# Last batch's final head group and output chunk: transposes moved from DMA to TensorE, splitting shared between ScalarE and VectorE

A Trainium2 kernel in raw Bass, reviewed for correctness before it was run.

## The reference

~~~python
import numpy as np
import jax
import jax.numpy as jnp
def _softmax(x, axis=-1):
    return jax.nn.softmax(x, axis=axis)
def _gelu(x):
    return jax.nn.gelu(x, approximate=True)
def _silu(x):
    return jax.nn.silu(x)
def _sigmoid(x):
    return jax.nn.sigmoid(x)
def _layernorm(x, axis=-1, eps=1e-05):
    m = jnp.mean(x, axis=axis, keepdims=True)
    v = jnp.var(x, axis=axis, keepdims=True)
    return (x - m) / jnp.sqrt(v + eps)
def _scatter_add(tgt, idx, src, axis=0):
    return tgt.at[idx].add(src)
def _segment_sum(src, seg, n):
    return jax.ops.segment_sum(src, seg, n)
kernel_name = 'mk_adj_preln_d1_adj_r2_9347f2'
def setup_inputs(seed: int=0):
    np.random.seed(seed)
    _w = jnp.asarray
    def _rec_inputs():
        import jax
        import jax.numpy as jnp
        _gk = jax.random.key(seed)
        x = 7.22e-05 + 1 * jax.random.normal(jax.random.fold_in(_gk, 1), (32, 256, 512), jnp.float32)
        _a = jax.random.bernoulli(jax.random.fold_in(_gk, 2), 0.0078125, (32, 256, 256))
        _a = jnp.logical_or(_a, jnp.swapaxes(_a, -1, -2))
        _a = jnp.logical_or(_a, jnp.eye(256, dtype=bool))
        _af = _a.astype(jnp.float32)
        _af = _af * jax.random.uniform(jax.random.fold_in(_gk, 3), (32, 256, 256), jnp.float32, 0.05, 4.42607)
        adj = _af
        return (x, adj)
    x, adj = _rec_inputs()
    def _L0_gnn_setup():
        import jax, jax.numpy as jnp
        import numpy as np
        NUM_HEADS = 16
        key = jax.random.key(seed)
        ks = jax.random.split(key, 7)
        B, N, D = (16, 256, 512)
        return {'x': jax.random.normal(ks[0], (B, N, D), dtype=jnp.float32), 'spatial_encoding': jax.random.normal(ks[1], (B, N, N), dtype=jnp.float32), 'edge_encoding': jax.random.normal(ks[2], (B, N, N), dtype=jnp.float32), 'Wq': jax.random.normal(ks[3], (D, D), dtype=jnp.float32) * D ** (-0.5), 'Wk': jax.random.normal(ks[4], (D, D), dtype=jnp.float32) * D ** (-0.5), 'Wv': jax.random.normal(ks[5], (D, D), dtype=jnp.float32) * D ** (-0.5), 'Wo': jax.random.normal(ks[6], (D, D), dtype=jnp.float32) * D ** (-0.5)}
    _L0_gnn_all = _L0_gnn_setup()
    _L0_gnn_in = {k: v for k, v in _L0_gnn_all.items() if k in ('Wq', 'Wk', 'Wv', 'Wo')}
    del _L0_gnn_all
    return {'x': x, 'adj': adj, 'L0_gnn_Wq': _L0_gnn_in['Wq'], 'L0_gnn_Wk': _L0_gnn_in['Wk'], 'L0_gnn_Wv': _L0_gnn_in['Wv'], 'L0_gnn_Wo': _L0_gnn_in['Wo']}
def reference(x, adj, L0_gnn_Wq, L0_gnn_Wk, L0_gnn_Wv, L0_gnn_Wo):
    import jax
    import jax.numpy as jnp
    def _L0_gnn_ref(x, spatial_encoding, edge_encoding, Wq, Wk, Wv, Wo):
        import jax, jax.numpy as jnp
        import numpy as np
        NUM_HEADS = 16
        B, N, D = x.shape
        H = NUM_HEADS
        hd = D // H
        scale = D ** (-0.5)
        def split_heads(t):
            return t.reshape(B, N, H, hd).transpose(0, 2, 1, 3)
        q = split_heads(x @ Wq.T)
        k = split_heads(x @ Wk.T)
        v = split_heads(x @ Wv.T)
        bias = (spatial_encoding + edge_encoding)[:, None]
        a = jnp.einsum('bhnd,bhmd->bhnm', q, k) * scale + bias
        row_nonzero = jnp.any(a != 0, axis=-1, keepdims=True)
        a = jnp.where(row_nonzero, a, -jnp.inf)
        p = jax.nn.softmax(a, axis=-1)
        p = jnp.where(jnp.isnan(p), 0.0, p)
        o = jnp.einsum('bhnm,bhmd->bhnd', p, v)
        o = o.transpose(0, 2, 1, 3).reshape(B, N, D)
        return o @ Wo.T
    h = jnp.maximum(_layernorm(x, axis=-1), 0.0)
    x = x + _L0_gnn_ref(h, adj, adj, L0_gnn_Wq, L0_gnn_Wk, L0_gnn_Wv, L0_gnn_Wo)
    return x
_drawn_inputs = setup_inputs
def setup_inputs(seed=0):
    import zlib
    import numpy as np
    out = dict(_drawn_inputs(seed))
    spreads = {}
    factors = {'L0_gnn_Wq': 3.433, 'L0_gnn_Wk': 3.386}
    for name, (base, spread) in spreads.items():
        noise = np.random.default_rng([zlib.crc32(name.encode()), seed]).standard_normal(out[name].shape)
        drawn = base * np.exp(spread * noise) if base else spread * noise
        out[name] = jnp.asarray(drawn.astype(out[name].dtype))
    for name, factor in factors.items():
        out[name] = (out[name] * factor).astype(out[name].dtype)
    return out
~~~

## The kernel before

This version passed the check below.

Parts that the change does not touch are left out, as marked.

~~~python
import concourse.bass as bass
from concourse import mybir
from contextlib import ExitStack
F32 = mybir.dt.float32
F16 = mybir.dt.float16
I32 = mybir.dt.int32
ACT = mybir.ActivationFunctionType
ALU = mybir.AluOpType
AX = mybir.AxisListType
NB, N, D, H = 32, 256, 512, 16
HD = D // H
P = 128
NU = N // P
NC = D // P
HC = P // HD
EPS = 1e-5
H_UP = 10
W_UP = 14
DOWN = 2.0 ** -19
UP = H_UP + W_UP - 19
K_UP = 16.0 * D ** -0.5
K_SUM_DOWN = 1.0 / N
Y_C = ()
YJ = HC - 1
X_BEFORE = [sum(not (c in Y_C and j == YJ) for c in range(NC) for j in range(HC) if HC * c + j < h) for h in range(H + 1)]
X_HEADS = X_BEFORE[H]
X_RING = 5
JOBS = ("q01", "q23", "k01", "k23", "v0", "v1", "o0", "o1")
NJ = len(JOBS)
class Slot:
    def __init__(self, i, off, prev, cur, nxt):
        self.i, self.off = i, off
        self.prev, self.cur, self.nxt = prev, cur, nxt
# ... lines 34 to 44 left out
def emit(nc, x_d, adj_d, wq_d, wk_d, wv_d, wo_d, out_d):
# ... lines 46 to 49 left out
    with ctx:
        def sb(name, shape, dt=F32):
            return ctx.enter_context(nc.sbuf_tensor(name, shape, dt))
        def sem(name):
            return ctx.enter_context(nc.semaphore(name))
# ... lines 55 to 91 left out
        logits = sb("logits", [P, 4, NU, N])
        probs = sb("probs", [P, 4, NU, N])
        row_min = sb("row_min", [P, 2, NU, H])
        row_sum = sb("row_sum", [P, 2, NU, H])
# ... lines 96 to 99 left out
        norm_t = sb("norm_t", [P, N])
        o_norm = sb("o_norm", [P, 2, N])
        p16 = sb("p16", [P, 2, HC, 2, NU * N], F16)
        pt16 = sb("pt16", [P, 2, HC, 4 * NU, P], F16)
        o_hi = sb("o_hi", [P, 2, NC, N], F16)
        o_lo = sb("o_lo", [P, 2, NC, N], F16)
        ps = ctx.enter_context(nc.psum_tensor("ps", [P, 8, 512], F32))
        S_BANK, PV_BANK, PJ_BANK, AUX_BANK = 0, 4, 5, 7
        W_BANKS, TOP_COL = 4, P
        w_in = [sem(f"w_in{w}") for w in range(4)]
        x_in = [sem(f"x_in{i}") for i in range(X_RING)]
        adj_in = [sem(f"adj_in{i}") for i in range(2)]
        out_done = [sem(f"out_done{i}") for i in range(2)]
        consts_set = sem("consts_set")
        ident_set = sem("ident_set")
        consts_dve = sem("consts_dve")
        w_max_found = sem("w_max_found")
        ones_set = sem("ones_set")
        w_row_turned = sem("w_row_turned")
        w_row_max_found = sem("w_row_max_found")
        w_top_found = sem("w_top_found")
        scale_step = sem("scale_step")
        scales_ready = sem("scales_ready")
        wt_ready = sem("wt_ready")
        wt_hi_taken = sem("wt_hi_taken")
        wt_taken = sem("wt_taken")
# ... lines 126 to 138 left out
        scores_ready = sem("scores_ready")
        logits_ready = sem("logits_ready")
        probs_ready = sem("probs_ready")
        pv_done = sem("pv_done")
        p_hi = sem("p_hi")
        p_split = sem("p_split")
# ... lines 145 to 148 left out
        norm_ready = sem("norm_ready")
        norm_turned = sem("norm_turned")
        norm_taken = sem("norm_taken")
        o_ready = sem("o_ready")
        o_hi_ready = sem("o_hi_ready")
        o_split = sem("o_split")
        def need(eng, s, value):
            if isinstance(value, int) and value <= 0:
                return
            eng.wait_ge(s, value)
        def by_dma(h):
            return h % HC != YJ or h // HC not in Y_C
        def x_count(b, h):
            return X_HEADS * b + X_BEFORE[h]
        def turns_of(b, c, k):
            cs = [x for x in range(NC) if x % 2 == c % 2 and by_dma(HC * x + k)]
            return len(cs) * b + len([x for x in cs if x < c])
        AUX_USES = [("h", 0, 0), ("h", 0, 1)]
        for b in range(-1, NB + 1):
            slot_uses = [(0, ("y", b - 1, NC - 1)), (4, ("y", b, 0)), (8, ("y", b, 1)), (12, ("y", b, 2)),
                         (13, ("row", b + 1))]
            slot_uses += [(9, ("h", b + 2, 0)), (12, ("h", b + 2, 1))] if b < 0 else \
                         [(5, ("h", b + 2, 0)), (9, ("h", b + 2, 1))]
            for at, key in sorted(slot_uses):
                if 0 <= key[1] < NB and not (key[0] == "y" and key[2] not in Y_C):
                    AUX_USES.append(key)
        AUX_NO = {key: n for n, key in enumerate(AUX_USES)}
# ... lines 176 to 183 left out
        def full_step(t, j):
            if t.nxt:
                return 3 if j == 5 and not t.prev else 1
            return {6: 7, 7: 1}[j]
        def taken_step(t, j):
# ... lines 189 to 193 left out
        def head(t, s):
            d = s // H
            return (d, s % H) if t.has(d) else (None, None)
        def group(t, c):
            d = c // NC
            return (d, c % NC) if t.has(d) else (None, None)
        def residuals(t, s):
            if not t.nxt and s in (10, 12):
                return [(t.batch(-1), (s - 10) // 2)]
            if t.nxt and t.prev and s == 14:
# ... lines 204 to 215 left out
        WO_STEP = 11
        def job_at(t, s):
            if t.first and s >= H // 2:
                return s // 2 - 2 if s >= 12 else None
            if not t.nxt:
                return s // 2 + 2 if s in range(8, 12) else None
            return s // 2
        def v_steps(t):
# ... lines 224 to 226 left out
        def pair(i):
            a = Slot(i, 1, True, True, True)
            return a, Slot(i, 2, True, True, True)
        last = Slot(0, NB - 1, True, True, False)
        tail = Slot(0, NB, True, False, False)
        LOOPS = (NB - 2) // 2
        def run(eng, slot):
            slot(first)
            slot(second)
            for i in range(LOOPS):
                for t in pair(i):
                    slot(t)
            slot(last)
            slot(tail)
        block = ctx.enter_context(nc.Block())
        @block.sync
        def _(sp):
            def load_w(w, w_d):
                sp.dma_start(w_nat[:, w], w_d.rearrange("(o p) k -> p o k", p=P)).then_inc(w_in[w], 16)
            sp.dma_start(xs[:, 0], xv[0]).then_inc(x_in[0], 16)
            load_w(0, wq_d)
            load_w(1, wk_d)
            load_w(2, wv_d)
            sp.dma_start(xs[:, 1], xv[1]).then_inc(x_in[1], 16)
            sp.dma_start(adj_raw[:, 0], av[0]).then_inc(adj_in[0], 16)
            load_w(3, wo_d)
            def turn(t, s):
                d, h = head(t, s)
                if d is None or not by_dma(h):
                    return
                c, k = h // HC, h % HC
                sp.wait_ge(p_split, x_count(t.batch(d), h) + 1)
                need(sp, pv_done, NC * t.batch(d) + (c - 1))
                sp.dma_start_transpose(pt16[:, c % 2, k], p16[:, c % 2, k].rearrange("p l n -> p (l n)"))\
                  .then_inc(pt16_in[c % 2][k], 16)
            def slot(t):
                for s in range(H):
                    turn(t, s - 1)
                    if s == 0 and later(t, 2):
                        need(sp, adj_scaled, t.batch(1))
                        need(sp, adj_checked, t.batch(1))
# ... lines 268 to 276 left out
            for i in range(2):
                sp.wait_ge(out_done[i], 16 * NU * (NB // 2))
        @block.gpsimd
        def _(pool):
            g = nc.gpsimd
            g.memset(ident[:], 0.0).then_inc(consts_set, 1)
            g.memset(minus_half[:], -0.5).then_inc(consts_set, 1)
            pool.wait_ge(consts_set, 2)
            g.affine_select(out=ident[:], in_=ident[:], compare_op=ALU.not_equal, fill=1.0, base=0,
                            pattern=[[-1, P]], channel_multiplier=1).then_inc(ident_set, 1)
            pool.wait_ge(ident_set, 1)
# ... lines 288 to 293 left out
                    pool.wait_ge(aux_full, aux_after("h", t.batch(1), 1))
                for u in range(NU):
                    g.tensor_scalar(xn[:, u, :], xs[:, t.batch(d) % X_RING, u, :], neg_mean[:, u:u + 1],
                                    rstd[:, u:u + 1], ALU.add, ALU.mult).then_inc(xn_ready, 1)
            layernorm(first, 1)
            def scale_adj(t):
                pool.wait_ge(adj_in[t.par(1)], 16 * t.half(1) + 16)
                need(pool, logits_ready, NU * H * t.batch(0))
                g.tensor_scalar(adj_s[:, t.par(1)], adj_raw[:, t.par(1)], adj_scale[:, 0:1], 1.0,
                                ALU.mult, ALU.mult).then_inc(adj_scaled, 1)
            def split_probs(t, s):
                d, h = head(t, s)
                if d is None or not by_dma(h):
                    return
                c, k = h // HC, h % HC
                pool.wait_ge(p_hi, x_count(t.batch(d), h) + 1)
                g.tensor_tensor(p16[:, c % 2, k, 1], probs[:, h % 4].rearrange("p u n -> p (u n)"),
                                p16[:, c % 2, k, 0], ALU.subtract).then_inc(p_split, 1)
            def spread_norm(t, d, c):
                pool.wait_ge(norm_step, 2 * (NC * t.batch(d) + c) + 2)
                need(pool, norm_turned, NC * t.batch(d) + (c - 1))
                wide = [P, NU, HC, HD]
                g.tensor_tensor(norm[:, c % 2].rearrange("p u (j d) -> p u j d", j=HC),
                                recip[:].unsqueeze(3).broadcast_to(wide), some[:].unsqueeze(3).broadcast_to(wide),
                                ALU.mult).then_inc(norm_ready, 1)
            def take_o(t, d, c):
                pool.wait_ge(o_ready, NC * t.batch(d) + (c + 1))
                if c == 0:
                    pool.wait_ge(pj_full, NJ * t.batch(d) + NJ)
                g.tensor_scalar(o_hi[:, t.par(d), c, :], o_norm[:, c % 2], 1.0, 1.0, ALU.mult, ALU.mult)\
                 .then_inc(o_hi_ready, 1)
                pool.wait_ge(o_hi_ready, NC * t.batch(d) + (c + 1))
                g.tensor_tensor(o_lo[:, t.par(d), c, :], o_norm[:, c % 2], o_hi[:, t.par(d), c, :],
                                ALU.subtract).then_inc(o_split, 1)
            def slot(t):
                if t.first:
                    pool.wait_ge(scales_ready, 2)
                for s in range(H):
                    if s == 0 and t.prev:
                        spread_norm(t, -1, NC - 1)
                    if s % 4 == 0 and s >= 4 and t.cur:
                        spread_norm(t, 0, s // 4 - 1)
                    if s in (3, 7) and t.prev:
                        take_o(t, -1, NC - 2 + s // 4)
                    if s in (11, 15) and t.cur:
                        take_o(t, 0, s // 4 - 2)
                    split_probs(t, s)
                    if s == 3 and later(t, 2):
                        layernorm(t, 2)
                    if s == 7 and t.nxt:
                        scale_adj(t)
                    if s == 11 and t.nxt:
                        pool.wait_ge(pj_hi, 4 * t.batch(1) + 4)
                        g.tensor_tensor(k_diag[:], k_sum[:].unsqueeze(2).broadcast_to([P, NC, HC]),
                                        head_mask[:].unsqueeze(1).broadcast_to([P, NC, HC]), ALU.mult)\
# ... lines 349 to 351 left out
        def _(act):
            a = nc.scalar
            def take_weights(w):
                act.wait_ge(scales_ready, w + 1)
                for kc in range(NC):
                    take_weight(w, kc, kc % W_BANKS)
            def take_weight(w, kc, bank):
                act.wait_ge(wt_ready, NC * w + kc + 1)
                a.activation(w_hi[:, w, kc, :], ps[:, bank, :], ACT.Copy, scale=w_scale[:, w:w + 1])\
                 .then_inc(wt_hi_taken, 1)
            def take_h(t, d, k, full):
                act.wait_ge(aux_full, full)
                a.activation(ht_hi[:, t.par(d), 2 * k:2 * k + 2, :],
                             ps[:, AUX_BANK, :].rearrange("p (c n) -> p c n", c=2), ACT.Relu)\
# ... lines 366 to 370 left out
            def exp_rows(t, s):
                d, h = head(t, s)
                if d is None:
                    return
                b, g = t.batch(d), h - HC
                if g < 0:
                    b, g = b - 1, g + H
                if b >= 0 and by_dma(g):
                    act.wait_ge(p_split, x_count(b, g) + 1)
                elif b >= 0:
                    act.wait_ge(aux_full, aux_after("y", b, g // HC))
                for u in range(NU):
                    act.wait_ge(logits_ready, NU * H * t.batch(d) + (NU * h + u + 1))
                    e = a.activation(probs[:, h % 4, u, :], logits[:, h % 4, u, :], ACT.Exp,
                                     bias=row_min[:, t.par(d), u, h:h + 1], scale=-1.0,
                                     accum_out=row_sum[:, t.par(d), u, h:h + 1])
                e.then_inc(probs_ready, 1)
            def round_probs(t, s):
                d, h = head(t, s)
                if d is None or not by_dma(h):
                    return
                c, k = h // HC, h % HC
                act.wait_ge(probs_ready, H * t.batch(d) + (h + 1))
                need(act, pt16_in[c % 2][k], 16 * turns_of(t.batch(d), c, k))
                a.activation(p16[:, c % 2, k, 0], probs[:, h % 4].rearrange("p u n -> p (u n)"), ACT.Copy)\
                 .then_inc(p_hi, 1)
            def take_q(t, g):
                act.wait_ge(pj_full, pj_full_at(t, g))
                if g == 0:
                    need(act, scores_ready, NC * t.batch(0))
                    if not t.first:
                        act.wait_ge(aux_full, aux_after("row", t.batch(0)))
                a.activation(q_hi[:, t.par(1), 2 * g:2 * g + 2, :],
                             ps[:, PJ_BANK + g, :].rearrange("p (c n) -> p c n", c=2), ACT.Copy,
                             scale=-DOWN).then_inc(pj_hi, 1)
            def take_k(t, g):
                act.wait_ge(pj_full, pj_full_at(t, 2 + g))
                for c in range(2):
                    e = a.activation(k_hi[:, t.par(1), 2 * g + c, :], ps[:, PJ_BANK + g, N * c:N * c + N], ACT.Copy,
                                     scale=DOWN, accum_out=k_sum[:, 2 * g + c:2 * g + c + 1])
                e.then_inc(pj_hi, 1)
            def take_v(t, d, u):
                act.wait_ge(pj_full, NJ * t.batch(d) + (5 + u))
                if u == 0:
                    need(act, pv_done, NC * t.batch(d - 1))
                a.activation(v_hi[:, t.par(d), u, :], ps[:, PJ_BANK + u, :], ACT.Copy, scale=DOWN)\
                 .then_inc(v_hi_ready, 1)
                if Y_C:
                    a.activation(v_y[:, t.par(d), u],
                                 ps[:, PJ_BANK + u, :].rearrange("p (c j d) -> p c j d", c=NC, j=HC)[:, :, YJ, :],
                                 ACT.Copy, scale=DOWN).then_inc(v_hi_ready, 1)
            def slot(t):
                for s in range(H):
                    if s == 0 and t is second:
                        take_v(t, 0, 1)
                    if s in v_steps(t) and t.nxt:
                        take_v(t, 1, v_steps(t).index(s))
                    if t.nxt:
                        if s in (2, 4):
                            take_q(t, s // 2 - 1)
                        if s in (6, 8):
                            take_k(t, s // 2 - 3)
                    if t.first and s == 8:
                        take_weights(2)
                    if t is second and s - 1 in range(WO_STEP, WO_STEP + NC):
                        kc = s - 1 - WO_STEP
                        take_weight(3, kc, PJ_BANK + kc % 2)
                    exp_rows(t, s + 2)
                    round_probs(t, s + 1)
                    if later(t, 2) and s in round_h_steps(t):
                        k = round_h_steps(t).index(s)
                        take_h(t, 2, k, aux_after("h", t.batch(2), k))
            run(act, slot)
        @block.vector
        def _(dve):
            v = nc.vector
            v.memset(w_up[:], 2.0 ** W_UP).then_inc(consts_dve, 1)
            v.memset(head_mask[:], 0.0).then_inc(consts_dve, 1)
            dve.wait_ge(consts_dve, 2)
            v.memset(w_up[:, 1:2], K_UP * 2.0 ** W_UP).then_inc(consts_dve, 1)
            for j in range(HC):
                v.memset(head_mask[HD * j:HD * j + HD, j:j + 1], K_SUM_DOWN).then_inc(consts_dve, 1)
# ... lines 453 to 457 left out
            def ln_mean_var(t, d):
# ... lines 459 to 462 left out
                dve.wait_ge(stat_step, step + 2 * NU)
                v.tensor_scalar(neg_mean[:], mean_var[:, :, 0], -1.0, None, ALU.mult).then_inc(ln_stats, 1)
                v.tensor_scalar(var_s[:], mean_var[:, :, 1], EPS, 2.0 ** (-2 * H_UP), ALU.add, ALU.mult)\
                 .then_inc(ln_stats, 1)
# ... lines 467 to 473 left out
            def weight_scale(w):
                one, step = slice(w, w + 1), 3 * w
                dve.wait_ge(w_top_found, w + 1)
                v.tensor_scalar(w_top[:, one], ps[:, PV_BANK, TOP_COL + w:TOP_COL + w + 1],
                                2.0 ** (-20 if w < 2 else -60), None, ALU.max).then_inc(scale_step, 1)
                dve.wait_ge(scale_step, step + 1)
                v.tensor_scalar(w_pow[:, one].bitcast(I32), w_top[:, one].bitcast(I32), 0x7F800000, None,
# ... lines 481 to 498 left out
            def weight_chunk_rest(w, kc, bank):
                dve.wait_ge(wt_hi_taken, NC * w + kc + 1)
                v.scalar_tensor_tensor(out=w_lo[:, w, kc, :], in0=ps[:, bank, :],
                                       scalar=w_scale[:, w:w + 1], in1=w_hi[:, w, kc, :],
                                       op0=ALU.mult, op1=ALU.subtract).then_inc(wt_taken, 1)
            def take_h(t, d, k, n_hi):
                dve.wait_ge(aux_hi, n_hi)
                two = ps[:, AUX_BANK, :].rearrange("p (c n) -> p c n", c=2)
                v.scalar_tensor_tensor(out=ht_lo[:, t.par(d), 2 * k:2 * k + 2, :], in0=two, scalar=0.0,
                                       in1=ht_hi[:, t.par(d), 2 * k:2 * k + 2, :],
                                       op0=ALU.max, op1=ALU.subtract).then_inc(aux_taken, 1)
            for u in range(NU):
                ln_statistics(first, 1, u)
# ... lines 512 to 522 left out
            def logit_rows(t, c, first_unit, last_unit):
                d, c = group(t, c)
                if d is None:
                    return
                b = t.batch(d)
# ... lines 528 to 531 left out
                for n in range(first_unit, last_unit):
                    h, u = HC * c + n // NU, n % NU
                    need(dve, probs_ready, H * b + (h - 3))
                    v.tensor_tensor_reduce(out=logits[:, h % 4, u, :],
                                           in0=ps[:, S_BANK + h % HC, N * u:N * u + N],
                                           in1=adj_s[:, t.par(d), u, :], scale=sigma[:, 0:1], scalar=3e38,
                                           op0=ALU.add, op1=ALU.min,
                                           accum_out=row_min[:, t.par(d), u, h:h + 1]).then_inc(logits_ready, 1)
            def invert(t, d, c):
                if c == 0:
                    dve.wait_ge(rows_tested, 2 * (t.batch(d) + 1))
                dve.wait_ge(probs_ready, H * t.batch(d) + HC * (c + 1))
                need(dve, norm_ready, NC * t.batch(d) + c)
                hs = slice(HC * c, HC * c + HC)
                v.reciprocal(recip[:], row_sum[:, t.par(d), :, hs]).then_inc(norm_step, 1)
                v.scalar_tensor_tensor(out=some[:], in0=row_min[:, t.par(d), :, hs], scalar=0.0,
                                       in1=some_qk[:, t.par(d), :, hs], op0=ALU.not_equal, op1=ALU.max)\
                 .then_inc(norm_step, 1)
            def take_o(t, d, c):
                dve.wait_ge(norm_taken, NC * t.batch(d) + (c + 1))
                dve.wait_ge(pv_done, NC * t.batch(d) + (c + 1))
                need(dve, o_split, NC * t.batch(d) + (c - 1))
                v.tensor_tensor(o_norm[:, c % 2], ps[:, PV_BANK, 0:N], norm_t[:], ALU.mult)\
                 .then_inc(o_ready, 1)
            def take_norm(t, d, c):
                dve.wait_ge(norm_turned, NC * t.batch(d) + (c + 1))
                need(dve, o_ready, NC * t.batch(d) + c)
                v.tensor_copy(norm_t[:], ps[:, PV_BANK, N:2 * N]).then_inc(norm_taken, 1)
            def take_probs_t(t, d, c):
                if c not in Y_C:
                    return
                dve.wait_ge(aux_full, aux_after("y", t.batch(d), c))
                need(dve, pv_done, NC * t.batch(d) + (c - 1))
                v.tensor_copy(probs_t[:, c % 2], ps[:, AUX_BANK, :].rearrange("p (m n) -> p m n", m=NU))\
                 .then_inc(aux_taken, 1)
            def take_v(t, d, u):
                dve.wait_ge(v_hi_ready, (2 if Y_C else 1) * (NU * t.batch(d) + u + 1))
                v.scalar_tensor_tensor(out=v_lo[:, t.par(d), u, :], in0=ps[:, PJ_BANK + u, :], scalar=DOWN,
                                       in1=v_hi[:, t.par(d), u, :], op0=ALU.mult, op1=ALU.subtract)\
                 .then_inc(pj_taken[u], 2 if t.batch(d) < 2 else 1)
            def take_qk(t, j):
# ... lines 573 to 575 left out
                v.scalar_tensor_tensor(out=lo[:, t.par(1), 2 * g:2 * g + 2, :].rearrange("p c n -> p (c n)"),
                                       in0=ps[:, PJ_BANK + g, :], scalar=-DOWN if j < 2 else DOWN,
                                       in1=hi[:, t.par(1), 2 * g:2 * g + 2, :].rearrange("p c n -> p (c n)"),
                                       op0=ALU.mult, op1=ALU.subtract).then_inc(pj_taken[g], taken_step(t, j))
            def check_adj(t):
                dve.wait_ge(adj_in[t.par(1)], 16 * t.half(1) + 16)
                v.tensor_reduce(out=adj_max[:, t.par(1), :], in_=adj_raw[:, t.par(1)], axis=AX.X, op=ALU.max,
                                apply_absolute_value=True).then_inc(adj_checked, 1)
            def test_rows(t):
# ... lines 585 to 592 left out
                dve.sem_inc(aux_taken, 1)
                v.tensor_scalar(some_qk[:, t.par(1)], some_qk[:, t.par(1)], 0.0, None, ALU.not_equal)\
                 .then_inc(rows_tested, 1)
            def residual(b, u):
                dve.wait_ge(pj_full, NJ * (b + 2) + (7 + u))
                v.scalar_tensor_tensor(out=xs[:, b % X_RING, u, :], in0=ps[:, PJ_BANK + u, :],
                                       scalar=out_scale[:, 0:1], in1=xs[:, b % X_RING, u, :],
                                       op0=ALU.mult, op1=ALU.add)\
                 .then_inc(pj_taken[u], 4 if b >= NB - 2 else 1)
            LOGITS = {1: (0, 3), 2: (3, 6), 3: (6, 8)}
            def slot(t):
                for s in range(H):
                    if s in (0, 4) and t.prev:
                        take_norm(t, -1, NC - 2 + s // 4)
                    if s % 4 == 0 and s >= 8 and t.cur:
                        take_norm(t, 0, s // 4 - 2)
                    if s in (2, 6) and t.prev:
                        take_o(t, -1, NC - 2 + s // 4)
                    if s % 4 == 2 and s >= 10 and t.cur:
                        take_o(t, 0, s // 4 - 2)
                    for b, u in residuals(t, s):
                        residual(b, u)
                    if s == 1 and t is second:
                        take_v(t, 0, 1)
                    if s - 1 in v_steps(t) and t.nxt:
                        take_v(t, 1, v_steps(t).index(s - 1))
                    if s in (3, 5, 7, 9) and t.nxt:
                        take_qk(t, (s - 3) // 2)
                    if s % 4 == 3 and t.cur:
                        invert(t, 0, s // 4)
                    if s % 4:
                        logit_rows(t, (s + 3) // 4, *LOGITS[s % 4])
                    if later(t, 2):
                        if s == (5 if t.first else 0):
                            for u in range(NU):
                                ln_statistics(t, 2, u)
                        if s == (5 if t.first else 2):
                            ln_mean_var(t, 2)
                        if s in take_h_steps(t):
                            k = take_h_steps(t).index(s)
                            take_h(t, 2, k, 2 * t.batch(2) + (k + 1))
                    if t.nxt:
                        if s == (10 if t.first else 4):
                            check_adj(t)
                        if s == 15:
                            test_rows(t)
                    if s == 0 and t.prev:
                        take_probs_t(t, -1, NC - 1)
                    if s % 4 == 0 and s >= 4 and t.cur:
                        take_probs_t(t, 0, s // 4 - 1)
                    if t.first:
# ... lines 644 to 649 left out
                        if s == 8:
                            weight_rest(2)
                    if t is second:
                        if s - 1 in range(WO_STEP, WO_STEP + NC):
                            kc = s - 1 - WO_STEP
# ... lines 655 to 657 left out
        def _(pe):
            mm, tr = nc.tensor.matmul, nc.tensor.transpose
            pe.wait_ge(ident_set, 1)
            def turn_h(t, d, k):
# ... lines 662 to 676 left out
            def turn_max(w):
                pe.wait_ge(w_max_found, w + 1)
                need(pe, scale_step, 3 * w)
                tr(ps[0:1, PV_BANK, 0:P], w_max[:, w:w + 1], ident[:]).then_inc(w_row_turned, 1)
            def spread_max(w):
                pe.wait_ge(ones_set, 1)
# ... lines 683 to 702 left out
            THREE = ((0, 0), (0, 1), (1, 0))
            W = (w_hi, w_lo)
            HT = (ht_hi, ht_lo)
            O = (o_hi, o_lo)
# ... lines 707 to 728 left out
            def project_last(t, d, c):
                pe.wait_ge(o_split, NC * t.batch(d) + (c + 1))
                for u in range(NU):
                    if c == 0:
                        pe.wait_ge(pj_taken[u], bank_free_at(tail, 6 + u))
                    for k, (a, b) in enumerate(THREE):
                        m = mm(ps[:, PJ_BANK + u, :], O[a][:, t.par(d), c, P * u:P * u + P], W[b][:, 3, c, :],
                               start=(c == 0 and k == 0), stop=(c == NC - 1 and k == len(THREE) - 1))
                    if c == NC - 1:
                        m.then_inc(pj_full, full_step(tail, 6 + u))
            def project(t, s):
                j, part = job_at(t, s), s % 2
                if j is None or not t.uses(j) or t is tail:
                    return
                if part == 0:
# ... lines 744 to 746 left out
                    if j == 6:
                        pe.wait_ge(o_split, NC * t.batch(0))
                    if t.first and j in (0, 2, 4):
                        pe.wait_ge(wt_taken, NC * (1 + {0: 0, 2: 1, 4: 2}[j]))
# ... lines 751 to 758 left out
            def scores(t, c):
                d, c = group(t, c)
                if d is None:
                    return
                b = t.batch(d)
                if c == 0:
                    for g in range(2):
                        pe.wait_ge(pj_taken[g], (NJ // 2) * b + 2)
                need(pe, logits_ready, NU * (H * b + HC * c))
                Q, K = (q_hi, q_lo), (k_hi, k_lo)
                for u in range(NU):
                    for i, (x, y) in enumerate(THREE):
                        for j in range(HC):
                            m = mm(ps[:, S_BANK + j, N * u:N * u + N],
                                   Q[x][HD * j:HD * j + HD, t.par(d), c, P * u:P * u + P],
                                   K[y][HD * j:HD * j + HD, t.par(d), c, :], start=(i == 0), stop=(i == 2))
                m.then_inc(scores_ready, 1)
            def turn_probs(t, d, c):
                if c not in Y_C:
                    return
                b = t.batch(d)
                pe.wait_ge(probs_ready, H * b + (HC * c + YJ + 1))
                pe.wait_ge(aux_taken, aux_before("y", b, c))
                for mh in range(NU):
                    for u in range(NU):
                        m = tr(ps[:, AUX_BANK, N * mh + P * u:N * mh + P * u + P],
                               probs[:, YJ, u, P * mh:P * mh + P], ident[:])
                m.then_inc(aux_full, 1)
            def turn_norm(t, d, c):
                pe.wait_ge(norm_ready, NC * t.batch(d) + (c + 1))
                need(pe, o_ready, NC * t.batch(d) + c)
                if t is second and c == 0:
                    pe.wait_ge(scale_step, 3 * 3 + 1)
                for u in range(NU):
                    m = tr(ps[:, PV_BANK, N + P * u:N + P * u + P],
                           norm[:, c % 2, u, :], ident[:])
                m.then_inc(norm_turned, 1)
            def values(t, d, c):
                for k in range(HC):
                    if by_dma(HC * c + k):
                        pe.wait_ge(pt16_in[c % 2][k], 16 * (turns_of(t.batch(d), c, k) + 1))
                pe.wait_ge(norm_taken, NC * t.batch(d) + (c + 1))
                if c in Y_C:
                    pe.wait_ge(aux_taken, aux_after("y", t.batch(d), c))
                if c == 0:
                    for u in range(NU):
                        pe.wait_ge(pj_taken[u], (NJ // 2) * t.batch(d) + 3)
                for mh in range(NU):
                    for j in range(HC):
                        o = ps[HD * j:HD * j + HD, PV_BANK, 0:N]
                        h = HC * c + j
                        if not by_dma(h):
                            m = mm(o, v_y[:, t.par(d), mh, c, :], probs_t[:, c % 2, mh, :],
                                   start=(mh == 0), stop=(mh == NU - 1))
                            continue
                        for i, (a, b) in enumerate(THREE):
                            m = mm(o, (v_hi, v_lo)[a][:, t.par(d), mh, HD * h:HD * h + HD],
                                   pt16[:, c % 2, j, 2 * NU * b + mh:2 * NU * b + mh + NU + 1:NU, :],
                                   start=(mh == 0 and i == 0), stop=(mh == NU - 1 and i == len(THREE) - 1))
                m.then_inc(pv_done, 1)
            def row_test(t):
                pe.wait_ge(k_diag_ready, t.batch(1) + 1)
# ... lines 821 to 826 left out
            def slot(t):
                for s in range(H):
# ... lines 829 to 835 left out
                    if t.first and s == 12:
                        pe.wait_ge(wt_taken, 3 * NC)
                    if s == 0 and t.prev:
                        turn_probs(t, -1, NC - 1)
                    if s % 4 == 0 and s >= 4 and t.cur:
                        turn_probs(t, 0, s // 4 - 1)
                    if s == 3 and t.prev:
                        turn_norm(t, -1, NC - 1)
                    if t.cur and s >= 4 and s % 4 == 3:
                        turn_norm(t, 0, s // 4 - 1)
                    if later(t, 2) and s in turn_h_steps(t):
                        turn_h(t, 2, turn_h_steps(t).index(s))
                    project(t, s)
                    if s % 4 == 0:
                        scores(t, s // 4 + 1)
                    if s in (0, 4) and t.prev:
                        values(t, -1, NC - 2 + s // 4)
                    if t.cur and s >= 8 and s % 4 == 0:
                        values(t, 0, s // 4 - 2)
                    if t.nxt and s == 13:
                        row_test(t)
                    if t is second and s in range(WO_STEP, WO_STEP + NC):
                        turn_last_weights(s - WO_STEP)
                    if t is last and s == 14:
                        project_last(t, 0, 0)
                    if t is tail and s in (0, 4, 5):
                        project_last(t, -1, (1, 2, 3)[s and s - 3])
            run(pe, slot)
_INS = ["x", "adj", "L0_gnn_Wq", "L0_gnn_Wk", "L0_gnn_Wv", "L0_gnn_Wo"]
def kernel(**inputs):
    import numpy as _np
    import concourse.bacc as _bacc
    from concourse import mybir as _mybir
    from concourse.bass_utils import run_bass_kernel_spmd as _run
    nc = _bacc.Bacc("TRN2", target_bir_lowering=False, num_devices=1)
    arrays, args = {}, []
    for name in _INS:
        a = _np.ascontiguousarray(inputs[name])
        arrays[f"in_{name}"] = a
        args.append(nc.dram_tensor(f"in_{name}", a.shape, _mybir.dt.from_np(a.dtype), kind="ExternalInput").ap())
    out = nc.dram_tensor("out_0", inputs["x"].shape, _mybir.dt.float32, kind="ExternalOutput").ap()
# ... lines 877 to 879 left out
~~~

## The change

The change shortens the end of the kernel, where no later batch hides the latency of the DMA transposes. For heads 12 to 15 of batch 31, TensorE transposes the fp32 probabilities into the four idle score banks. VectorE and ScalarE then split them into the fp16 high and low halves of `pt16`. The last output chunk is also split on ScalarE and VectorE instead of GpSimd, so that the final projection can start sooner.

~~~diff
--- before.py
+++ after.py
@@ -109,8 +109,11 @@
         w_in = [sem(f"w_in{w}") for w in range(4)]
         x_in = [sem(f"x_in{i}") for i in range(X_RING)]
         adj_in = [sem(f"adj_in{i}") for i in range(2)]
         out_done = [sem(f"out_done{i}") for i in range(2)]
+        last_turned = sem("last_turned")
+        last_hi = sem("last_hi")
+        last_split = sem("last_split")
         consts_set = sem("consts_set")
         ident_set = sem("ident_set")
         consts_dve = sem("consts_dve")
         w_max_found = sem("w_max_found")
@@ -157,8 +160,10 @@
                 return
             eng.wait_ge(s, value)
         def by_dma(h):
             return h % HC != YJ or h // HC not in Y_C
+        def by_pe(b, h):
+            return b == NB - 1 and h >= H - HC
         def x_count(b, h):
             return X_HEADS * b + X_BEFORE[h]
         def turns_of(b, c, k):
             cs = [x for x in range(NC) if x % 2 == c % 2 and by_dma(HC * x + k)]
@@ -251,9 +256,9 @@
             sp.dma_start(adj_raw[:, 0], av[0]).then_inc(adj_in[0], 16)
             load_w(3, wo_d)
             def turn(t, s):
                 d, h = head(t, s)
-                if d is None or not by_dma(h):
+                if d is None or not by_dma(h) or by_pe(t.batch(d), h):
                     return
                 c, k = h // HC, h % HC
                 sp.wait_ge(p_split, x_count(t.batch(d), h) + 1)
                 need(sp, pv_done, NC * t.batch(d) + (c - 1))
@@ -302,9 +307,9 @@
                 g.tensor_scalar(adj_s[:, t.par(1)], adj_raw[:, t.par(1)], adj_scale[:, 0:1], 1.0,
                                 ALU.mult, ALU.mult).then_inc(adj_scaled, 1)
             def split_probs(t, s):
                 d, h = head(t, s)
-                if d is None or not by_dma(h):
+                if d is None or not by_dma(h) or by_pe(t.batch(d), h):
                     return
                 c, k = h // HC, h % HC
                 pool.wait_ge(p_hi, x_count(t.batch(d), h) + 1)
                 g.tensor_tensor(p16[:, c % 2, k, 1], probs[:, h % 4].rearrange("p u n -> p (u n)"),
@@ -332,9 +337,9 @@
                     if s == 0 and t.prev:
                         spread_norm(t, -1, NC - 1)
                     if s % 4 == 0 and s >= 4 and t.cur:
                         spread_norm(t, 0, s // 4 - 1)
-                    if s in (3, 7) and t.prev:
+                    if s in (3, 7) and t.prev and not (t is tail and s == 7):
                         take_o(t, -1, NC - 2 + s // 4)
                     if s in (11, 15) and t.cur:
                         take_o(t, 0, s // 4 - 2)
                     split_probs(t, s)
@@ -386,15 +391,23 @@
                                      accum_out=row_sum[:, t.par(d), u, h:h + 1])
                 e.then_inc(probs_ready, 1)
             def round_probs(t, s):
                 d, h = head(t, s)
-                if d is None or not by_dma(h):
+                if d is None or not by_dma(h) or by_pe(t.batch(d), h):
                     return
                 c, k = h // HC, h % HC
                 act.wait_ge(probs_ready, H * t.batch(d) + (h + 1))
                 need(act, pt16_in[c % 2][k], 16 * turns_of(t.batch(d), c, k))
                 a.activation(p16[:, c % 2, k, 0], probs[:, h % 4].rearrange("p u n -> p (u n)"), ACT.Copy)\
                  .then_inc(p_hi, 1)
+            def round_last(j):
+                act.wait_ge(last_turned, j + 1)
+                a.activation(pt16[:, 1, j, 0:2 * NU, :], ps[:, S_BANK + j, :].rearrange("p (l n) -> p l n", l=2 * NU),
+                             ACT.Copy).then_inc(last_hi, 1)
+            def round_last_o():
+                act.wait_ge(o_ready, NC * NB)
+                a.activation(o_hi[:, (NB - 1) % 2, NC - 1, :], o_norm[:, (NC - 1) % 2], ACT.Copy)\
+                 .then_inc(o_hi_ready, 1)
             def take_q(t, g):
                 act.wait_ge(pj_full, pj_full_at(t, g))
                 if g == 0:
                     need(act, scores_ready, NC * t.batch(0))
@@ -436,8 +449,12 @@
                         kc = s - 1 - WO_STEP
                         take_weight(3, kc, PJ_BANK + kc % 2)
                     exp_rows(t, s + 2)
                     round_probs(t, s + 1)
+                    if t is last and s in (14, 15):
+                        round_last(s - 12)
+                    if t is tail and s == 6:
+                        round_last_o()
                     if later(t, 2) and s in round_h_steps(t):
                         k = round_h_steps(t).index(s)
                         take_h(t, 2, k, aux_after("h", t.batch(2), k))
             run(act, slot)
@@ -552,8 +569,22 @@
                 dve.wait_ge(pv_done, NC * t.batch(d) + (c + 1))
                 need(dve, o_split, NC * t.batch(d) + (c - 1))
                 v.tensor_tensor(o_norm[:, c % 2], ps[:, PV_BANK, 0:N], norm_t[:], ALU.mult)\
                  .then_inc(o_ready, 1)
+            def round_last(j):
+                dve.wait_ge(last_turned, j + 1)
+                dve.wait_ge(pv_done, NC * (NB - 1) + 2)
+                v.tensor_copy(pt16[:, 1, j, 0:2 * NU, :], ps[:, S_BANK + j, :].rearrange("p (l n) -> p l n", l=2 * NU))\
+                 .then_inc(last_hi, 1)
+            def rest_last(j):
+                dve.wait_ge(last_hi, j + 1)
+                v.tensor_tensor(pt16[:, 1, j, 2 * NU:4 * NU, :],
+                                ps[:, S_BANK + j, :].rearrange("p (l n) -> p l n", l=2 * NU),
+                                pt16[:, 1, j, 0:2 * NU, :], ALU.subtract).then_inc(last_split, 1)
+            def rest_last_o():
+                dve.wait_ge(o_hi_ready, NC * NB)
+                v.tensor_tensor(o_lo[:, (NB - 1) % 2, NC - 1, :], o_norm[:, (NC - 1) % 2],
+                                o_hi[:, (NB - 1) % 2, NC - 1, :], ALU.subtract).then_inc(o_split, 1)
             def take_norm(t, d, c):
                 dve.wait_ge(norm_turned, NC * t.batch(d) + (c + 1))
                 need(dve, o_ready, NC * t.batch(d) + c)
                 v.tensor_copy(norm_t[:], ps[:, PV_BANK, N:2 * N]).then_inc(norm_taken, 1)
@@ -619,8 +650,14 @@
                     if s in (3, 5, 7, 9) and t.nxt:
                         take_qk(t, (s - 3) // 2)
                     if s % 4 == 3 and t.cur:
                         invert(t, 0, s // 4)
+                    if t is last and s >= 12:
+                        if s < 14:
+                            round_last(s - 12)
+                        rest_last(s - 12)
+                    if t is tail and s == 6:
+                        rest_last_o()
                     if s % 4:
                         logit_rows(t, (s + 3) // 4, *LOGITS[s % 4])
                     if later(t, 2):
                         if s == (5 if t.first else 0):
@@ -783,8 +820,16 @@
                     for u in range(NU):
                         m = tr(ps[:, AUX_BANK, N * mh + P * u:N * mh + P * u + P],
                                probs[:, YJ, u, P * mh:P * mh + P], ident[:])
                 m.then_inc(aux_full, 1)
+            def turn_last_probs(j):
+                pe.wait_ge(logits_ready, NU * H * NB)
+                pe.wait_ge(probs_ready, H * NB - HC + j + 1)
+                for u in range(NU):
+                    for mh in range(NU):
+                        m = tr(ps[:, S_BANK + j, P * (2 * u + mh):P * (2 * u + mh) + P],
+                               probs[:, j, u, P * mh:P * mh + P], ident[:])
+                m.then_inc(last_turned, 1)
             def turn_norm(t, d, c):
                 pe.wait_ge(norm_ready, NC * t.batch(d) + (c + 1))
                 need(pe, o_ready, NC * t.batch(d) + c)
                 if t is second and c == 0:
@@ -793,10 +838,12 @@
                     m = tr(ps[:, PV_BANK, N + P * u:N + P * u + P],
                            norm[:, c % 2, u, :], ident[:])
                 m.then_inc(norm_turned, 1)
             def values(t, d, c):
+                if by_pe(t.batch(d), HC * c):
+                    pe.wait_ge(last_split, HC)
                 for k in range(HC):
-                    if by_dma(HC * c + k):
+                    if by_dma(HC * c + k) and not by_pe(t.batch(d), HC * c + k):
                         pe.wait_ge(pt16_in[c % 2][k], 16 * (turns_of(t.batch(d), c, k) + 1))
                 pe.wait_ge(norm_taken, NC * t.batch(d) + (c + 1))
                 if c in Y_C:
                     pe.wait_ge(aux_taken, aux_after("y", t.batch(d), c))
@@ -855,8 +902,10 @@
                     if t.nxt and s == 13:
                         row_test(t)
                     if t is second and s in range(WO_STEP, WO_STEP + NC):
                         turn_last_weights(s - WO_STEP)
+                    if t is last and s >= 12:
+                        turn_last_probs(s - 12)
                     if t is last and s == 14:
                         project_last(t, 0, 0)
                     if t is tail and s in (0, 4, 5):
                         project_last(t, -1, (1, 2, 3)[s and s - 3])
~~~

## The check

The check is the build for the chip, then a run in the instruction-level simulator with its race detector on. The run must end, and the outputs must be finite and agree with the reference within bounds. The ways it can end:

A. it passes
B. a data race: two accesses to the same memory (SBUF, PSUM or DRAM) that nothing orders, a PSUM bank conflict among them
C. a semaphore race: a wait that different increments can meet, or an increment or clear that is not ordered with a wait and can change what the wait sees
D. deadlock or hang: instructions wait on each other for ever, whether the build finds the cycle, the simulator stops, or the run times out
E. NaN or inf turns up in an output or on the way
F. wrong values: finite, but they differ from the reference by more than the check allows
G. a read of memory that was never written or still holds another tile's data, or an access out of bounds
H. the build refuses the kernel: no space, an operand or instruction that the hardware rules do not allow, or a check of the builder such as low-precision accumulation
I. the chip stops the program with an error

## The review, before the run

**Skipped old path.** `by_pe` is true only for b = 31, h ≥ 12. `turn`, `split_probs` and `round_probs` all skip those heads, including `turn(tail, -1)`. The last `p_split` wait in `exp_rows` is for g = h − 4 ≤ 11, so it needs none of the missing increments. `values` skips the matching `pt16_in` waits and takes `last_split >= 4` instead. Safe.

**Layout.** `values` reads blocks 4b + mh and 4b + mh + 2, so the block index is 4b + 2u + mh. `turn_last_probs` writes column block `2 * u + mh` from `probs[:, j, u, P*mh:...]`. These match. All 512 columns of each bank are written. Rounding to fp16 and then subtracting is the same arithmetic as before.

**Score banks 0 to 3.** TensorE waits `logits_ready >= 1024`, which is every VectorE read of the scores, and `probs_ready >= 508 + j + 1`. Each j has its own bank. Safe.

**`pt16[:, 1]` reuse.** Chunk 1 is read by `values(t, 0, 1)` at s = 12, ahead of turn 0 in TensorE order. VectorE also waits `pv_done >= 126`. ScalarE waits only `last_turned`, but that increment follows those matmuls on the in-order TensorE queue. Safe.

**Deadlock.** `take_norm(1)` and `residual(30, 1)` precede `round_last(0)` on VectorE. TensorE's `turn_norm(0, 2)` at s = 15 needs `take_o(0, 1)`, which precedes `rest_last(2)`. In the tail, `take_o(3)`, `round_last_o`, `rest_last_o` and `project_last(3)` form a chain without a cycle.

**`last_hi`: least trusted.** It has two producers. VectorE increments it for j = 0, 1 at s = 12, 13, and ScalarE for j = 2, 3 at s = 14, 15. The consumer is `dve.wait_ge(last_hi, j + 1)`, which assumes the increments arrive in the order of j.

ScalarE's j = 2 waits only `last_turned >= 3`. Between turn 0 and turn 2 TensorE waits only on `logits_ready` and `probs_ready`. No TensorE wait there depends on VectorE's `round_last(0)` or `round_last(1)`.

So ScalarE's increment for j = 2 is concurrent with both VectorE increments. The wait for 1 can be met by j = 2 instead of j = 0. The wait for 2 can be met by j = 0 and j = 2 while `round_last(1)` is still writing.

The timing makes this plausible. VectorE must run copy 0, subtract 0 and copy 1, each over 512 elements. TensorE needs only two further groups of four transposes before ScalarE can start.

`rest_last` then reads a `pt16` high half whose writer is not known to be finished. The Trainium skill's VectorE page (DVE Perf Modes) says the pipeline drain does not make a same-engine read after write safe. These waits are therefore necessary.

j = 3 is better placed. Turn 3 follows `turn_norm(0, 2)`, which needs `o_ready >= 126`, issued after VectorE's wait for 2.

**`o_hi_ready` and `o_split`.** These two show the same pattern. GpSimd supplies increment 127 for chunk 2, and ScalarE or VectorE now supplies 128.

`round_last_o` waits `o_ready >= 128`. The chain behind that wait contains `o_split >= 126` but nothing from GpSimd's chunk 2. GpSimd's wait for `o_hi_ready >= 127` can formally be met by ScalarE's increment.

`project_last(2)` waits `o_split >= 127`, which VectorE's chunk 3 increment could meet before GpSimd's chunk 2 low half lands. GpSimd very likely arrives first, but no wait enforces it.

The semaphores whose increments are visible in the earlier version each had one producing engine, so counts named particular events. Three semaphores now break that. A detector that follows ordering rather than lucky timing should object, first at `last_hi`. If it reports only memory accesses, the same hole appears as a race on `pt16`.

**Build.** Three more semaphores, one PSUM input per VectorE instruction, fp16 outputs to SBUF only. Nothing to refuse.

Chances: A 19%, B 9%, C 65%, D 2%, E 0.5%, F 2%, G 1%, H 1%, I 0.5%.

Forecast: C

## The result

The version failed with a semaphore race.

~~~text
SemaphoreRace: Activation (I-8928) increments semaphore 114:last_hi from 1 to 2 and is not ordered after DVE (I-13860)'s wait for it >= 1, which can be met by DVE (I-13858) (incremented it to 1) and also by this update: on hardware the wait may pass after either.
~~~

## The repair

A later version passed the same check. Against the failing version:

~~~diff
--- before.py
+++ after.py
@@ -106,18 +106,21 @@
         ps = ctx.enter_context(nc.psum_tensor("ps", [P, 8, 512], F32))
         S_BANK, PV_BANK, PJ_BANK, AUX_BANK = 0, 4, 5, 7
         W_BANKS, TOP_COL = 4, P
         w_in = [sem(f"w_in{w}") for w in range(4)]
         x_in = [sem(f"x_in{i}") for i in range(X_RING)]
         adj_in = [sem(f"adj_in{i}") for i in range(2)]
         out_done = [sem(f"out_done{i}") for i in range(2)]
         last_turned = sem("last_turned")
         last_hi = sem("last_hi")
+        last_hi_act = sem("last_hi_act")
+        last_o_hi = sem("last_o_hi")
+        last_o_split = sem("last_o_split")
         last_split = sem("last_split")
         consts_set = sem("consts_set")
         ident_set = sem("ident_set")
         consts_dve = sem("consts_dve")
         w_max_found = sem("w_max_found")
         ones_set = sem("ones_set")
         w_row_turned = sem("w_row_turned")
         w_row_max_found = sem("w_row_max_found")
         w_top_found = sem("w_top_found")
@@ -396,23 +399,23 @@
                     return
                 c, k = h // HC, h % HC
                 act.wait_ge(probs_ready, H * t.batch(d) + (h + 1))
                 need(act, pt16_in[c % 2][k], 16 * turns_of(t.batch(d), c, k))
                 a.activation(p16[:, c % 2, k, 0], probs[:, h % 4].rearrange("p u n -> p (u n)"), ACT.Copy)\
                  .then_inc(p_hi, 1)
             def round_last(j):
                 act.wait_ge(last_turned, j + 1)
                 a.activation(pt16[:, 1, j, 0:2 * NU, :], ps[:, S_BANK + j, :].rearrange("p (l n) -> p l n", l=2 * NU),
-                             ACT.Copy).then_inc(last_hi, 1)
+                             ACT.Copy).then_inc(last_hi_act, 1)
             def round_last_o():
                 act.wait_ge(o_ready, NC * NB)
                 a.activation(o_hi[:, (NB - 1) % 2, NC - 1, :], o_norm[:, (NC - 1) % 2], ACT.Copy)\
-                 .then_inc(o_hi_ready, 1)
+                 .then_inc(last_o_hi, 1)
             def take_q(t, g):
                 act.wait_ge(pj_full, pj_full_at(t, g))
                 if g == 0:
                     need(act, scores_ready, NC * t.batch(0))
                     if not t.first:
                         act.wait_ge(aux_full, aux_after("row", t.batch(0)))
                 a.activation(q_hi[:, t.par(1), 2 * g:2 * g + 2, :],
                              ps[:, PJ_BANK + g, :].rearrange("p (c n) -> p c n", c=2), ACT.Copy,
                              scale=-DOWN).then_inc(pj_hi, 1)
@@ -570,26 +573,29 @@
                 need(dve, o_split, NC * t.batch(d) + (c - 1))
                 v.tensor_tensor(o_norm[:, c % 2], ps[:, PV_BANK, 0:N], norm_t[:], ALU.mult)\
                  .then_inc(o_ready, 1)
             def round_last(j):
                 dve.wait_ge(last_turned, j + 1)
                 dve.wait_ge(pv_done, NC * (NB - 1) + 2)
                 v.tensor_copy(pt16[:, 1, j, 0:2 * NU, :], ps[:, S_BANK + j, :].rearrange("p (l n) -> p l n", l=2 * NU))\
                  .then_inc(last_hi, 1)
             def rest_last(j):
-                dve.wait_ge(last_hi, j + 1)
+                if j < 2:
+                    dve.wait_ge(last_hi, j + 1)
+                else:
+                    dve.wait_ge(last_hi_act, j - 1)
                 v.tensor_tensor(pt16[:, 1, j, 2 * NU:4 * NU, :],
                                 ps[:, S_BANK + j, :].rearrange("p (l n) -> p l n", l=2 * NU),
                                 pt16[:, 1, j, 0:2 * NU, :], ALU.subtract).then_inc(last_split, 1)
             def rest_last_o():
-                dve.wait_ge(o_hi_ready, NC * NB)
+                dve.wait_ge(last_o_hi, 1)
                 v.tensor_tensor(o_lo[:, (NB - 1) % 2, NC - 1, :], o_norm[:, (NC - 1) % 2],
-                                o_hi[:, (NB - 1) % 2, NC - 1, :], ALU.subtract).then_inc(o_split, 1)
+                                o_hi[:, (NB - 1) % 2, NC - 1, :], ALU.subtract).then_inc(last_o_split, 1)
             def take_norm(t, d, c):
                 dve.wait_ge(norm_turned, NC * t.batch(d) + (c + 1))
                 need(dve, o_ready, NC * t.batch(d) + c)
                 v.tensor_copy(norm_t[:], ps[:, PV_BANK, N:2 * N]).then_inc(norm_taken, 1)
             def take_probs_t(t, d, c):
                 if c not in Y_C:
                     return
                 dve.wait_ge(aux_full, aux_after("y", t.batch(d), c))
                 need(dve, pv_done, NC * t.batch(d) + (c - 1))
@@ -758,19 +764,22 @@
                         out.append((ps[:, PJ_BANK + g, :], O[a][:, t.par(-1), c, P * g:P * g + P],
                                     W[b][:, 3, c, :], i == 0, i == len(steps) - 1))
                 else:
                     steps = [(kc, a, b) for kc in range(NC) for a, b in THREE]
                     for i, (kc, a, b) in enumerate(steps):
                         out.append((ps[:, PJ_BANK + g, :], HT[a][:, t.par(1), kc, P * g:P * g + P],
                                     W[b][:, 2, kc, :], i == 0, i == len(steps) - 1))
                 return out
             def project_last(t, d, c):
-                pe.wait_ge(o_split, NC * t.batch(d) + (c + 1))
+                if c < NC - 1:
+                    pe.wait_ge(o_split, NC * t.batch(d) + (c + 1))
+                else:
+                    pe.wait_ge(last_o_split, 1)
                 for u in range(NU):
                     if c == 0:
                         pe.wait_ge(pj_taken[u], bank_free_at(tail, 6 + u))
                     for k, (a, b) in enumerate(THREE):
                         m = mm(ps[:, PJ_BANK + u, :], O[a][:, t.par(d), c, P * u:P * u + P], W[b][:, 3, c, :],
                                start=(c == 0 and k == 0), stop=(c == NC - 1 and k == len(THREE) - 1))
                     if c == NC - 1:
                         m.then_inc(pj_full, full_step(tail, 6 + u))
             def project(t, s):
~~~

## Which parts matter

Each of these was run through the same check:

- only the part of the repair at lines 115 to 115 (from `last_split = sem("last_split")`) of the failing version: failed with a semaphore race, as before
- the repair without its part at lines 405 to 405 (from `ACT.Copy).then_inc(last_hi, 1)`) of the failing version: failed with a semaphore race, as before
- the repair without its part at lines 409 to 409 (from `.then_inc(o_hi_ready, 1)`) of the failing version: failed with a semaphore race ("SemaphoreRace: Activation (I-8932) increments semaphore 167:o_hi_ready from 127 to 128 and is not ordered after Pool (I-4150)'s wait for it >= 127, which can be met by Pool (I-4148) (incremented it to 127) and also by this update: on hardware the wait may pass after either.")
- the repair without its part at lines 579 to 579 (from `dve.wait_ge(last_hi, j + 1)`) of the failing version: deadlocked ("DeadlockException: Deadlock detected! / simulate(): machine quiescent with 42 timeline(s) still parked — deadlock: /   core 0 I-13871: parked on SemWait { wait: SyncWait { sync_type: semaphore, id: 114, ant_name: Some("last_hi"), wait_mode: sem_ge_imm, wait_value: Some(3), wait_reg: None }, receive_overhead_ns: 7 }")
- the repair without its part at lines 584 to 586 (from `dve.wait_ge(o_hi_ready, NC * NB)`) of the failing version: deadlocked ("DeadlockException: Deadlock detected! / simulate(): machine quiescent with 18 timeline(s) still parked — deadlock: /   core 0 I-13893: parked on SemWait { wait: SyncWait { sync_type: semaphore, id: 167, ant_name: Some("o_hi_ready"), wait_mode: sem_ge_imm, wait_value: Some(128), wait_reg: None }, receive_overhead_ns: 7 }")
- the repair without its part at lines 767 to 767 (from `pe.wait_ge(o_split, NC * t.batch(d) + (c + 1))`) of the failing version: deadlocked ("DeadlockException: Deadlock detected! / simulate(): machine quiescent with 17 timeline(s) still parked — deadlock: /   core 0 I-13894: parked on SemWait { wait: SyncWait { sync_type: semaphore, id: 141, ant_name: Some("pj_full"), wait_mode: sem_ge_imm, wait_value: Some(271), wait_reg: None }, receive_overhead_ns: 11 }")

## Why

**The fault.** `last_hi` has two producing engines and one consumer that counts. VectorE's `round_last(j)` increments it for j = 0 and 1, and ScalarE's `round_last(j)` increments it for j = 2 and 3. VectorE's `rest_last(j)` then waits with `dve.wait_ge(last_hi, j + 1)`. That wait is right only if the four increments land in the order of j, and no line enforces that order.

ScalarE's j = 2 waits only for `last_turned >= 3`. TensorE reaches that increment through `turn_last_probs(0)`, `(1)` and `(2)`, whose waits are on `logits_ready` and `probs_ready`. The last logits of batch 31 are issued at s = 11, before VectorE's first copy at s = 12. TensorE therefore depends on nothing from VectorE's two copies, and neither does ScalarE.

**How the message arises.** The ScalarE increment takes the value from 1 to 2, and a VectorE instruction had taken it to 1. VectorE's first increment comes from `round_last(0)`, and ScalarE's first from its j = 2. So I-13858 is the copy for j = 0, I-13860 holds the wait of `rest_last(0)`, and I-8928 is ScalarE's j = 2. In the simulated run, j = 2 arrived before VectorE's j = 1.

The detector names the wait for 1, which either increment can satisfy. The wait for 2 in `rest_last(1)` is also exposed. With the value already 2, it can pass while `round_last(1)` is still writing the high half that the subtraction reads.

**The first half of the repair.** ScalarE now increments `last_hi_act`. `rest_last` waits on `last_hi` for j < 2, and on `last_hi_act` for `j - 1`, which is 1 and 2, otherwise. Each count now names the write that it guards, so this is a cure and does not merely silence the check. The two edits belong together:
- Without the producer edit, the race came back as before.
- Without the wait edit, the run deadlocked on `last_hi` at 3, because VectorE supplies only two increments.

**The second half.** `o_hi_ready` had the same defect, hidden behind the first report. GpSimd supplies 127 for chunk 2 (4·31 + 3), and ScalarE's `round_last_o` supplied 128. The repair without its `last_o_hi` increment failed with exactly that race, ScalarE against GpSimd's wait for 127.

Moving VectorE's wait to `last_o_hi` is the matching half. Without that part, which also holds the move to `last_o_split`, VectorE parked on `o_hi_ready` at 128, which nothing reaches.

The repair also gives `rest_last_o` its own `last_o_split`, with `project_last` waiting on it for c = 3. Leave out the `project_last` edit and the run deadlocks. In code order, TensorE's wait at tail s = 5 is for `o_split >= 128`. GpSimd stops at 127, and VectorE's `rest_last_o` at s = 6 increments only `last_o_split`. VectorE then stands in the later `residual(31, 0)`, waiting for `pj_full >= 271` (8·33 + 7), which TensorE would give only after passing its own wait.

**What has no part in it.** The TensorE transposes, the `by_pe` skips, the block layout and the reuse of the score banks stay unchanged in the passing version. Declaring the three new semaphores alone changed nothing.

**What is not settled.** No run keeps `o_split` shared while curing the other two. By the code, VectorE's increment could meet TensorE's wait for 127. Whether the detector would report it is not run.

## On a chip

By the code it could do harm: `rest_last(1)` can start before `round_last(1)` has finished writing `pt16`, which could give a wrong low half and a wrong result with no error. The Trainium skill's page "VectorE: DVE Perf Modes" bears on this: it reports measured stale reads between consecutive VectorE instructions with no semaphore, of a per-partition statistic and of a tile's tail. It does not report a whole tile read in the order in which it was written, as here. The `o_hi_ready` case needs ScalarE's chunk 3 increment to land before GpSimd's chunk 2 one, and no chip run of either case is shown.

## The review in hindsight

The review named the semaphore, the pair of increments and the letter. The deciding step was "No TensorE wait there depends on VectorE's `round_last(0)` or `round_last(1)`." It followed the wait of ScalarE's j = 2 copy back through TensorE's program order and found no edge from VectorE's two copies, which makes the increments concurrent.

It also weighed the time, counting two further groups of transposes against copy, subtract and copy. The tool's "from 1 to 2" bears that out, because ScalarE's j = 2 did land before VectorE's j = 1.

It did not stop at the first find. It applied the same test to `o_hi_ready`, which a partial repair then showed to fail by itself at 127 to 128. Its finding on `o_split` follows from the code, but no run isolates it. Its finding that j = 3 is better placed agrees with the code: `turn_norm` at s = 15 needs `o_ready >= 126`, and VectorE issues that increment only after its wait for 2.

## What to carry to other kernels

When work is moved from one engine to another, list for each semaphore every engine that increments it. If a counting wait has two producers, each increment that could meet it early must be ordered after the wait or after all the increments that the wait counts, or each producer needs a semaphore of its own. Check semaphores that the change merely borrows, such as `o_hi_ready`, as closely as the new ones, because the report here named one race while a second stood behind it. Move producer and waiter together: splitting only one side brought back the race or a deadlock in the runs above.
